# Spacing work on the GpSimd queue between the indirect embedding gathers

A Trainium2 kernel in raw Bass, reviewed for correctness before it was run.

## The reference

~~~python
import numpy as np
import jax
import jax.numpy as jnp
def _softmax(x, axis=-1):
    return jax.nn.softmax(x, axis=axis)
def _gelu(x):
    return jax.nn.gelu(x, approximate=True)
def _silu(x):
    return jax.nn.silu(x)
def _sigmoid(x):
    return jax.nn.sigmoid(x)
def _layernorm(x, axis=-1, eps=1e-05):
    m = jnp.mean(x, axis=axis, keepdims=True)
    v = jnp.var(x, axis=axis, keepdims=True)
    return (x - m) / jnp.sqrt(v + eps)
def _scatter_add(tgt, idx, src, axis=0):
    return tgt.at[idx].add(src)
def _segment_sum(src, seg, n):
    return jax.ops.segment_sum(src, seg, n)
kernel_name = 'mk_dlrm_tower_d1_rec_r8_0f5ca0'
def setup_inputs(seed: int=0):
    np.random.seed(seed)
    _w = jnp.asarray
    def _rec_inputs():
        import jax
        import jax.numpy as jnp
        _tk = jax.random.key(seed)
        ids = jnp.stack([jax.random.randint(jax.random.fold_in(_tk, 200 + f), (512,), 0, v, jnp.int32) for f, v in enumerate([125000, 12500, 1000, 1250, 12500, 1000, 1000, 12500, 1250, 1000, 1250, 1000, 1000, 1000, 1250, 12500, 12500, 1000, 1250, 1250, 12500, 12500, 1000, 1000, 12500, 1000])], axis=1)
        tbl_0 = 0.05 * jax.random.normal(jax.random.fold_in(_tk, 500 + 0), (125000, 128), jnp.float32)
        tbl_1 = 0.05 * jax.random.normal(jax.random.fold_in(_tk, 500 + 1), (12500, 128), jnp.float32)
        tbl_2 = 0.05 * jax.random.normal(jax.random.fold_in(_tk, 500 + 2), (1000, 128), jnp.float32)
        tbl_3 = 0.05 * jax.random.normal(jax.random.fold_in(_tk, 500 + 3), (1250, 128), jnp.float32)
        tbl_4 = 0.05 * jax.random.normal(jax.random.fold_in(_tk, 500 + 4), (12500, 128), jnp.float32)
        tbl_5 = 0.05 * jax.random.normal(jax.random.fold_in(_tk, 500 + 5), (1000, 128), jnp.float32)
        tbl_6 = 0.05 * jax.random.normal(jax.random.fold_in(_tk, 500 + 6), (1000, 128), jnp.float32)
        tbl_7 = 0.05 * jax.random.normal(jax.random.fold_in(_tk, 500 + 7), (12500, 128), jnp.float32)
        tbl_8 = 0.05 * jax.random.normal(jax.random.fold_in(_tk, 500 + 8), (1250, 128), jnp.float32)
        tbl_9 = 0.05 * jax.random.normal(jax.random.fold_in(_tk, 500 + 9), (1000, 128), jnp.float32)
        tbl_10 = 0.05 * jax.random.normal(jax.random.fold_in(_tk, 500 + 10), (1250, 128), jnp.float32)
        tbl_11 = 0.05 * jax.random.normal(jax.random.fold_in(_tk, 500 + 11), (1000, 128), jnp.float32)
        tbl_12 = 0.05 * jax.random.normal(jax.random.fold_in(_tk, 500 + 12), (1000, 128), jnp.float32)
        tbl_13 = 0.05 * jax.random.normal(jax.random.fold_in(_tk, 500 + 13), (1000, 128), jnp.float32)
        tbl_14 = 0.05 * jax.random.normal(jax.random.fold_in(_tk, 500 + 14), (1250, 128), jnp.float32)
        tbl_15 = 0.05 * jax.random.normal(jax.random.fold_in(_tk, 500 + 15), (12500, 128), jnp.float32)
        tbl_16 = 0.05 * jax.random.normal(jax.random.fold_in(_tk, 500 + 16), (12500, 128), jnp.float32)
        tbl_17 = 0.05 * jax.random.normal(jax.random.fold_in(_tk, 500 + 17), (1000, 128), jnp.float32)
        tbl_18 = 0.05 * jax.random.normal(jax.random.fold_in(_tk, 500 + 18), (1250, 128), jnp.float32)
        tbl_19 = 0.05 * jax.random.normal(jax.random.fold_in(_tk, 500 + 19), (1250, 128), jnp.float32)
        tbl_20 = 0.05 * jax.random.normal(jax.random.fold_in(_tk, 500 + 20), (12500, 128), jnp.float32)
        tbl_21 = 0.05 * jax.random.normal(jax.random.fold_in(_tk, 500 + 21), (12500, 128), jnp.float32)
        tbl_22 = 0.05 * jax.random.normal(jax.random.fold_in(_tk, 500 + 22), (1000, 128), jnp.float32)
        tbl_23 = 0.05 * jax.random.normal(jax.random.fold_in(_tk, 500 + 23), (1000, 128), jnp.float32)
        tbl_24 = 0.05 * jax.random.normal(jax.random.fold_in(_tk, 500 + 24), (12500, 128), jnp.float32)
        tbl_25 = 0.05 * jax.random.normal(jax.random.fold_in(_tk, 500 + 25), (1000, 128), jnp.float32)
        _rk = jax.random.fold_in(_tk, 7)
        r_dense_features = -0.000520686 + 1.00062 * jax.random.normal(jax.random.fold_in(_rk, 101), (512, 128), jnp.float32)
        W_top1 = 0.0405887 * jax.random.normal(jax.random.fold_in(_tk, 801), (607, 512), jnp.float32)
        W_top2 = 0.0441942 * jax.random.normal(jax.random.fold_in(_tk, 802), (512, 256), jnp.float32)
        W_top3 = 0.0625 * jax.random.normal(jax.random.fold_in(_tk, 803), (256, 1), jnp.float32)
        b_top1 = jnp.zeros((512,), jnp.float32)
        b_top2 = jnp.zeros((256,), jnp.float32)
        return (r_dense_features, ids, tbl_0, tbl_1, tbl_2, tbl_3, tbl_4, tbl_5, tbl_6, tbl_7, tbl_8, tbl_9, tbl_10, tbl_11, tbl_12, tbl_13, tbl_14, tbl_15, tbl_16, tbl_17, tbl_18, tbl_19, tbl_20, tbl_21, tbl_22, tbl_23, tbl_24, tbl_25, W_top1, b_top1, W_top2, b_top2, W_top3)
    r_dense_features, ids, tbl_0, tbl_1, tbl_2, tbl_3, tbl_4, tbl_5, tbl_6, tbl_7, tbl_8, tbl_9, tbl_10, tbl_11, tbl_12, tbl_13, tbl_14, tbl_15, tbl_16, tbl_17, tbl_18, tbl_19, tbl_20, tbl_21, tbl_22, tbl_23, tbl_24, tbl_25, W_top1, b_top1, W_top2, b_top2, W_top3 = _rec_inputs()
    def _L0_rec_setup():
        import jax, jax.numpy as jnp
        import numpy as np
        B, F, D = (2048, 26, 128)
        key = jax.random.key(seed)
        k1, k2 = jax.random.split(key)
        dense_features = jax.random.normal(k1, (B, D), dtype=jnp.float32)
        sparse_values = jax.random.normal(k2, (B, F, D), dtype=jnp.float32)
        return {'dense_features': dense_features, 'sparse_values': sparse_values}
    _L0_rec_all = _L0_rec_setup()
    _L0_rec_in = {k: v for k, v in _L0_rec_all.items() if k in ()}
    del _L0_rec_all
    return {'r_dense_features': r_dense_features, 'ids': ids, 'tbl_0': tbl_0, 'tbl_1': tbl_1, 'tbl_2': tbl_2, 'tbl_3': tbl_3, 'tbl_4': tbl_4, 'tbl_5': tbl_5, 'tbl_6': tbl_6, 'tbl_7': tbl_7, 'tbl_8': tbl_8, 'tbl_9': tbl_9, 'tbl_10': tbl_10, 'tbl_11': tbl_11, 'tbl_12': tbl_12, 'tbl_13': tbl_13, 'tbl_14': tbl_14, 'tbl_15': tbl_15, 'tbl_16': tbl_16, 'tbl_17': tbl_17, 'tbl_18': tbl_18, 'tbl_19': tbl_19, 'tbl_20': tbl_20, 'tbl_21': tbl_21, 'tbl_22': tbl_22, 'tbl_23': tbl_23, 'tbl_24': tbl_24, 'tbl_25': tbl_25, 'W_top1': W_top1, 'b_top1': b_top1, 'W_top2': W_top2, 'b_top2': b_top2, 'W_top3': W_top3}
def reference(r_dense_features, ids, tbl_0, tbl_1, tbl_2, tbl_3, tbl_4, tbl_5, tbl_6, tbl_7, tbl_8, tbl_9, tbl_10, tbl_11, tbl_12, tbl_13, tbl_14, tbl_15, tbl_16, tbl_17, tbl_18, tbl_19, tbl_20, tbl_21, tbl_22, tbl_23, tbl_24, tbl_25, W_top1, b_top1, W_top2, b_top2, W_top3):
    import jax
    import jax.numpy as jnp
    def _L0_rec_ref(dense_features, sparse_values):
        import jax, jax.numpy as jnp
        import numpy as np
        B, F, D = (2048, 26, 128)
        sd = jnp.einsum('bfd,bd->bf', sparse_values, dense_features)
        ss = jnp.einsum('bfd,bgd->bfg', sparse_values, sparse_values)
        iu, ju = jnp.triu_indices(F, k=1)
        pairs = ss[:, iu, ju]
        return jnp.concatenate([dense_features, sd, pairs], axis=1)
    e = jnp.stack([tbl_0[ids[:, 0]], tbl_1[ids[:, 1]], tbl_2[ids[:, 2]], tbl_3[ids[:, 3]], tbl_4[ids[:, 4]], tbl_5[ids[:, 5]], tbl_6[ids[:, 6]], tbl_7[ids[:, 7]], tbl_8[ids[:, 8]], tbl_9[ids[:, 9]], tbl_10[ids[:, 10]], tbl_11[ids[:, 11]], tbl_12[ids[:, 12]], tbl_13[ids[:, 13]], tbl_14[ids[:, 14]], tbl_15[ids[:, 15]], tbl_16[ids[:, 16]], tbl_17[ids[:, 17]], tbl_18[ids[:, 18]], tbl_19[ids[:, 19]], tbl_20[ids[:, 20]], tbl_21[ids[:, 21]], tbl_22[ids[:, 22]], tbl_23[ids[:, 23]], tbl_24[ids[:, 24]], tbl_25[ids[:, 25]]], axis=1)
    z = _L0_rec_ref(r_dense_features, e)
    z = z.reshape(z.shape[0], -1)
    h = jnp.concatenate([z, r_dense_features], axis=1)
    h = jnp.maximum(h @ W_top1 + b_top1, 0.0)
    h = jnp.maximum(h @ W_top2 + b_top2, 0.0)
    y = h @ W_top3
    return y
_drawn_inputs = setup_inputs
def setup_inputs(seed=0):
    import zlib
    import numpy as np
    out = dict(_drawn_inputs(seed))
    spreads = {'b_top1': (0.0, 0.1), 'b_top2': (0.0, 0.1)}
    factors = {}
    for name, (base, spread) in spreads.items():
        noise = np.random.default_rng([zlib.crc32(name.encode()), seed]).standard_normal(out[name].shape)
        drawn = base * np.exp(spread * noise) if base else spread * noise
        out[name] = jnp.asarray(drawn.astype(out[name].dtype))
    for name, factor in factors.items():
        out[name] = (out[name] * factor).astype(out[name].dtype)
    return out
~~~

## The kernel before

This version passed the check below.

~~~python
from contextlib import ExitStack
import concourse.bass as bass
from concourse import mybir
from concourse.alu_op_type import AluOpType as ALU
P = 128
B = 512
ROWS = [125000, 12500, 1000, 1250, 12500, 1000, 1000, 12500, 1250, 1000, 1250, 1000, 1000, 1000,
        1250, 12500, 12500, 1000, 1250, 1250, 12500, 12500, 1000, 1000, 12500, 1000]
F = len(ROWS)
D = 128
H1, H2 = 512, 256
BT = B // P
SEL_ROWS = 1000
SEL = [f for f in range(F) if ROWS[f] == SEL_ROWS][:8]
GAT = [f for f in range(F) if f not in SEL]
NS, NG = len(SEL), len(GAT)
SK = 8
SP = SEL_ROWS // SK
AK = 2
VK = SK - AK
OH = 6
OA = 2
PB = 3
VP = 32
NV = F + 1
COLS = 28
DENSE_AT, SEL_AT, GAT_AT = 0, 1, 1 + NS
VECTOR_OF = [0] + [1 + f for f in SEL] + [1 + f for f in GAT]
TWICE = VP - NV
QV = 4
QUADS = (NG + QV - 1) // QV
GP = P // 4
NEAR, RUN, FAR = 19, 13, 8
FAR_FIRST = (NEAR * VP - 2, NEAR * VP + NEAR + 1)
PAIRS = NEAR * RUN + 2 * FAR * FAR
KC = 3
CR = PAIRS // KC
KH = H1 // P
MH = H2 // P
BANK = 512
TR, IDS, IDS_A, GRAM = 0, 2, 4, 6
Z_BANK, H1_BANKS, H2_BANK = 2, (3, 5), 4
WARM = 10
def dlrm_tower(nc, x, ids, ids_sel, tables, w_pairs, w_dense, w2, small, y):
    fp32 = mybir.dt.float32
    fp32r = mybir.dt.float32r
    u32 = mybir.dt.uint32
    i32 = mybir.dt.int32
    ACT = mybir.ActivationFunctionType
    with ExitStack() as ctx:
        def sb(name, shape, dt=fp32):
            return ctx.enter_context(nc.sbuf_tensor(name, shape, dt))
        def sem(name):
            return ctx.enter_context(nc.semaphore(name))
        ids_sb = sb("ids_sb", [P, BT, F], u32)
        ids_raw = sb("ids_raw", [NS, B], i32)
        ids_f = sb("ids_f", [P, B], fp32r)
        pick = sb("pick", [P, NS, SP], fp32r)
        x_sb = sb("x_sb", [P, B])
        emb = sb("emb", [P, BT, NG, D])
        row_int = sb("row_int", [P, SK], i32)
        row_no = sb("row_no", [P, SK])
        row_neg = sb("row_neg", [P, SK])
        part = sb("part", [P, PB, SK * D])
        table_hi = sb("table_hi", [P, 2, SK, D], fp32r)
        table_lo = sb("table_lo", [P, 2, SK, D], fp32r)
        onehot = sb("onehot", [P, OH, B], fp32r)
        onehot_a = sb("onehot_a", [P, OA, B], fp32r)
        vecs = sb("vecs", [P, B, VP])
        gram = sb("gram", [P, 2, COLS * VP])
        picked = sb("picked", [P, 2, PAIRS])
        pairs = sb("pairs", [P, BT, KC, P])
        wp = sb("wp", [P, KC, H1])
        wd_two = sb("wd_two", [P, 2, H1])
        wd = sb("wd", [P, H1])
        w2_sb = sb("w2_sb", [P, KH, H2])
        small_sb = sb("small_sb", [P, KH + 2 * MH])
        h1 = sb("h1", [P, BT, KH, P])
        h2 = sb("h2", [P, BT, MH, P])
        y_sb = sb("y_sb", [1, B])
        ident = sb("ident", [P, P])
        zeros = sb("zeros", [P, B], mybir.dt.bfloat16)
        ps = ctx.enter_context(nc.psum_tensor("ps", [P, 8 * BANK], fp32))
        def bank(b, n=1):
            return ps[:, b * BANK:(b + n) * BANK]
        b1_sb = small_sb[:, 0:KH]
        b2_sb = small_sb[:, KH:KH + MH]
        w3_sb = small_sb[:, KH + MH:KH + 2 * MH]
        first_ids_in = sem("first_ids_in")
        ids_in = sem("ids_in")
        ids_sel_in = sem("ids_sel_in")
        x_in = sem("x_in")
        part_in = [sem(f"part_in{i}") for i in range(PB)]
        weights_in = sem("weights_in")
        emb_in = [[sem(f"emb_in{t}_{q}") for q in range(QUADS)] for t in range(BT)]
        ident_step = sem("ident_step")
        pick_ready = sem("pick_ready")
        zeros_ready = sem("zeros_ready")
        ids_f_zero = sem("ids_f_zero")
        ids_f_ready = sem("ids_f_ready")
        row_int_ready = sem("row_int_ready")
        row_no_ready = sem("row_no_ready")
        row_neg_ready = sem("row_neg_ready")
        wd_ready = sem("wd_ready")
        ids_spread = sem("ids_spread")
        ids_spread_a = sem("ids_spread_a")
        hi_ready = sem("hi_ready")
        lo_ready = sem("lo_ready")
        onehot_ready = sem("onehot_ready")
        distance_ready = sem("distance_ready")
        onehot_a_ready = sem("onehot_a_ready")
        onehot_used = sem("onehot_used")
        sel_kept = sem("sel_kept")
        dense_kept = sem("dense_kept")
        quad_transposed = sem("quad_transposed")
        quad_kept = sem("quad_kept")
        gram_done = sem("gram_done")
        gram_kept = sem("gram_kept")
        picked_ready = sem("picked_ready")
        pairs_done = sem("pairs_done")
        pairs_kept = sem("pairs_kept")
        h1_done = sem("h1_done")
        h1_kept_act = sem("h1_kept_act")
        h1_kept_dve = sem("h1_kept_dve")
        h2_done = sem("h2_done")
        h2_kept_act = sem("h2_kept_act")
        h2_kept_dve = sem("h2_kept_dve")
        y_done = sem("y_done")
        y_kept = sem("y_kept")
        y_out = sem("y_out")
        def quad(q):
            return range(q * QV, min(NG, q * QV + QV))
        def dve_onehot_use(c):
            return c // VK * SK + c % VK + 1
        def act_onehot_use(c):
            return c // AK * SK + VK + c % AK + 1
        def h2_place(m):
            return bank(Z_BANK)[:, KC * P:(KC + 1) * P] if m else bank(H2_BANK)[:, 0:P]
        block = ctx.enter_context(nc.Block())
        @block.sync
        def _(sp):
            def load_table(n):
                if n >= PB:
                    sp.wait_ge(hi_ready, n - PB + 1)
                    sp.wait_ge(lo_ready, n - PB + 1)
                sp.dma_start(part[0:SP, n % PB, :].rearrange("p (k d) -> p k d", k=SK),
                             tables[SEL[n]].rearrange("(p k) d -> p k d", k=SK)).then_inc(part_in[n % PB], 16)
            def load_gather_ids(t0, t1, loaded):
                sp.dma_start(ids_sb[:, t0:t1, :],
                             ids[t0 * P:t1 * P, :].rearrange("(t p) f -> p t f", p=P)).then_inc(loaded, 16)
            load_gather_ids(0, 1, first_ids_in)
            sp.dma_start(ids_raw[:, :], ids_sel).then_inc(ids_sel_in, 16)
            load_table(0)
            load_table(1)
            load_gather_ids(1, BT, ids_in)
            sp.dma_start(x_sb[:, :], x).then_inc(x_in, 16)
            for n in range(2, NS):
                load_table(n)
            sp.dma_start(wp[:, :, :], w_pairs.rearrange("k p n -> p k n")).then_inc(weights_in, 16)
            sp.dma_start(wd_two[:, :, :], w_dense.rearrange("a p n -> p a n")).then_inc(weights_in, 16)
            sp.dma_start(w2_sb[:, :, :], w2.rearrange("(k p) n -> p k n", p=P)).then_inc(weights_in, 16)
            sp.dma_start(small_sb[:, :], small).then_inc(weights_in, 16)
            for t in range(BT):
                sp.wait_ge(y_kept, t + 1)
                sp.dma_start(y[t * P:(t + 1) * P, :].rearrange("n a -> a n"),
                             y_sb[:, t * P:(t + 1) * P]).then_inc(y_out, 16)
            sp.wait_ge(y_out, 16 * BT)
        @block.gpsimd
        def _(pool):
            pool.iota(row_int[:, :], pattern=[[1, SK]], base=0, channel_multiplier=SK).then_inc(row_int_ready, 1)
            pool.memset(ident[:, :], 0.0).then_inc(ident_step, 1)
            pool.wait_ge(ident_step, 1)
            pool.affine_select(out=ident[:, :], in_=ident[:, :], compare_op=ALU.not_equal, fill=1.0,
                               base=0, pattern=[[-1, P]], channel_multiplier=1).then_inc(ident_step, 1)
            for t in range(BT):
                pool.wait_ge(ids_in if t else first_ids_in, 16)
                for i, f in enumerate(GAT):
                    pool.indirect_dma_start(
                        out=emb[:, t, i, :], out_offset=None, in_=tables[f],
                        in_offset=bass.IndirectOffsetOnAxis(ap=ids_sb[:, t, f:f + 1], axis=0),
                    ).then_inc(emb_in[t][i // QV], 16)
        @block.tensor
        def _(pe):
            def spread_ids(n):
                if n == 0:
                    pe.wait_ge(ids_f_ready, 1)
                    pe.wait_ge(pick_ready, 1)
                if n >= 2:
                    pe.wait_ge(onehot_ready, (n - 1) * VK)
                nc.tensor.matmul(bank(IDS + n % 2)[0:SP, :], pick[:, n, :], ids_f[:, :],
                                 start=True, stop=True).then_inc(ids_spread, 1)
                if n >= 2:
                    pe.wait_ge(distance_ready, (n - 1) * AK)
                nc.tensor.matmul(bank(IDS_A + n % 2)[0:SP, :], pick[:, n, :], ids_f[:, :],
                                 start=True, stop=True).then_inc(ids_spread_a, 1)
            def select(n):
                pe.wait_ge(hi_ready, n + 1)
                pe.wait_ge(lo_ready, n + 1)
                if n >= 2:
                    pe.wait_ge(sel_kept, n - 1)
                for k in range(SK):
                    if k < VK:
                        pe.wait_ge(onehot_ready, n * VK + k + 1)
                        hot = onehot[0:SP, (n * VK + k) % OH, :]
                    else:
                        c = n * AK + k - VK
                        pe.wait_ge(onehot_a_ready, c + 1)
                        hot = onehot_a[0:SP, c % OA, :]
                    out = bank(GRAM + n % 2)
                    nc.tensor.matmul(out, table_hi[0:SP, n % 2, k, :], hot, start=(k == 0), stop=False)
                    nc.tensor.matmul(out, table_lo[0:SP, n % 2, k, :], hot,
                                     start=False, stop=(k == SK - 1)).then_inc(onehot_used, 1)
            def transpose_quad(n):
                t, q = divmod(n, QUADS)
                if n == 0:
                    pe.wait_ge(ident_step, 2)
                pe.wait_ge(emb_in[t][q], 16 * len(quad(q)))
                if n >= 2:
                    pe.wait_ge(quad_kept, n - 1)
                for i, v in enumerate(quad(q)):
                    last = nc.tensor.transpose(bank(TR + n % 2)[:, i * P:(i + 1) * P], emb[:, t, v, :], ident[:, :])
                last.then_inc(quad_transposed, 1)
            def gram_tile(t):
                pe.wait_ge(quad_kept, (t + 1) * QUADS)
                if t == 0:
                    pe.wait_ge(dense_kept, 1)
                    pe.wait_ge(sel_kept, NS)
                else:
                    pe.wait_ge(gram_kept, 2 * t)
                for g in range(GP):
                    for s in range(4):
                        c = t * P + s * GP + g
                        last = nc.tensor.matmul(
                            ps[s * VP:(s + 1) * VP, GRAM * BANK + g * VP:GRAM * BANK + g * VP + COLS],
                            vecs[:, c, :], vecs[:, c, 0:COLS], start=True, stop=True)
                last.then_inc(gram_done, 1)
            def transpose_pairs(t):
                pe.wait_ge(picked_ready, 3 * (t + 1))
                if t:
                    pe.wait_ge(pairs_kept, t)
                    pe.wait_ge(h2_kept_dve, t)
                for k in range(KC):
                    last = nc.tensor.transpose(bank(Z_BANK)[0:CR, k * P:(k + 1) * P],
                                               picked[:, t % 2, k * CR:(k + 1) * CR], ident[:, :])
                last.then_inc(pairs_done, 1)
            def layer1(t):
                if t == 0:
                    pe.wait_ge(x_in, 16)
                    pe.wait_ge(weights_in, 64)
                    pe.wait_ge(wd_ready, 1)
                else:
                    pe.wait_ge(h1_kept_act, KH // 2 * t)
                    pe.wait_ge(h1_kept_dve, KH // 2 * t)
                outs = [bank(H1_BANKS[n // 2])[:, n % 2 * P:(n % 2 + 1) * P] for n in range(KH)]
                for n in range(KH):
                    nc.tensor.matmul(outs[n], wd[:, n * P:(n + 1) * P], x_sb[:, t * P:(t + 1) * P],
                                     start=(n % 2 == 0), stop=False)
                pe.wait_ge(pairs_kept, t + 1)
                for n in range(KH):
                    for k in range(KC):
                        last = nc.tensor.matmul(outs[n], wp[0:CR, k, n * P:(n + 1) * P], pairs[0:CR, t, k, :],
                                                start=False, stop=(k == KC - 1 and n % 2 == 1))
                    if n % 2:
                        last.then_inc(h1_done, 1)
            def layer2(t):
                pe.wait_ge(h1_kept_act, KH // 2 * (t + 1))
                pe.wait_ge(h1_kept_dve, KH // 2 * (t + 1))
                if t:
                    pe.wait_ge(y_kept, t)
                for m in range(MH):
                    out = h2_place(m)
                    for k in range(KH):
                        last = nc.tensor.matmul(out, w2_sb[:, k, m * P:(m + 1) * P], h1[:, t, k, :],
                                                start=(k == 0), stop=(k == KH - 1))
                    last.then_inc(h2_done, 1)
            def layer3(t):
                pe.wait_ge(h2_kept_act, t + 1)
                pe.wait_ge(h2_kept_dve, t + 1)
                for m in range(MH):
                    last = nc.tensor.matmul(bank(H2_BANK)[0:1, 2 * P:3 * P], w3_sb[:, m:m + 1], h2[:, t, m, :],
                                            start=(m == 0), stop=(m == MH - 1))
                last.then_inc(y_done, 1)
            pe.wait_ge(zeros_ready, 1)
            for _ in range(WARM):
                nc.tensor.matmul(bank(GRAM), zeros[:, 0:P], zeros[:, :], start=True, stop=True)
            spread_ids(0)
            for n in range(NS):
                if n + 1 < NS:
                    spread_ids(n + 1)
                select(n)
                transpose_quad(n)
            gram_tile(0)
            transpose_quad(8)
            transpose_quad(9)
            transpose_pairs(0)
            layer1(0)
            gram_tile(1)
            layer2(0)
            transpose_quad(10)
            transpose_quad(11)
            transpose_pairs(1)
            layer3(0)
            layer1(1)
            transpose_quad(12)
            layer2(1)
            transpose_quad(13)
            layer3(1)
            transpose_quad(14)
            gram_tile(2)
            transpose_quad(15)
            transpose_pairs(2)
            layer1(2)
            transpose_quad(16)
            layer2(2)
            transpose_quad(17)
            layer3(2)
            transpose_quad(18)
            transpose_quad(19)
            gram_tile(3)
            transpose_pairs(3)
            layer1(3)
            layer2(3)
            layer3(3)
        @block.scalar
        def _(act):
            def split_hi(n):
                if n >= 2:
                    act.wait_ge(onehot_used, SK * (n - 1))
                act.wait_ge(part_in[n % PB], 16 * (n // PB + 1))
                act.activation(table_hi[0:SP, n % 2, :, :], part[0:SP, n % PB, :].rearrange("p (k d) -> p k d", k=SK),
                               ACT.Copy).then_inc(hi_ready, 1)
            def one_hots(n):
                if n == 0:
                    act.wait_ge(row_neg_ready, 1)
                act.wait_ge(ids_spread_a, n + 1)
                for k in range(VK, SK):
                    c = n * AK + k - VK
                    if c >= OA:
                        act.wait_ge(onehot_used, act_onehot_use(c - OA))
                    hot = onehot_a[0:SP, c % OA, :]
                    act.activation(hot, bank(IDS_A + n % 2)[0:SP, :], ACT.Abs,
                                   bias=row_neg[0:SP, k:k + 1]).then_inc(distance_ready, 1)
                    act.wait_ge(distance_ready, c + 1)
                    act.activation(hot, hot.bitcast(fp32), ACT.Relu,
                                   bias=1.0, scale=-1.0).then_inc(onehot_a_ready, 1)
            def keep_vectors(place, src, kept):
                if place < TWICE:
                    act.activation(vecs[:, :, place:place + NV + 1:NV],
                                   src.rearrange("p (c a) -> p c a", a=1).broadcast_to([P, B, 2]),
                                   ACT.Copy).then_inc(kept, 1)
                else:
                    act.activation(vecs[:, :, place], src, ACT.Copy).then_inc(kept, 1)
            def keep_selected(n):
                act.wait_ge(onehot_used, SK * (n + 1))
                keep_vectors(SEL_AT + n, bank(GRAM + n % 2), sel_kept)
            def keep_quad(n):
                t, q = divmod(n, QUADS)
                act.wait_ge(quad_transposed, n + 1)
                v = quad(q)
                dst = vecs[:, t * P:(t + 1) * P, GAT_AT + v[0]:GAT_AT + v[-1] + 1]
                src = bank(TR + n % 2)[:, 0:len(v) * P].rearrange("p (v c) -> p c v", v=len(v))
                act.activation(dst, src, ACT.Copy).then_inc(quad_kept, 1)
            def pick_near(t):
                act.wait_ge(gram_kept, 2 * t + 1)
                if t >= 2:
                    act.wait_ge(pairs_done, t - 1)
                src = gram[:, t % 2, 1:1 + NEAR * (VP + 1)].rearrange("p (w a) -> p w a", w=NEAR)[:, :, 0:RUN]
                act.activation(picked[:, t % 2, 0:NEAR * RUN].rearrange("p (w a) -> p w a", w=NEAR), src,
                               ACT.Copy).then_inc(picked_ready, 1)
            def pick_far(t):
                act.wait_ge(gram_kept, 2 * t + 2)
                dst = picked[:, t % 2, NEAR * RUN:PAIRS].rearrange("p (b w a) -> p b w a", b=2, w=FAR)
                for b, first in enumerate(FAR_FIRST):
                    src = gram[:, t % 2, first:first + FAR * (VP + 1)].rearrange("p (w a) -> p w a", w=FAR)[:, :, 0:FAR]
                    act.activation(dst[:, b, :, :], src, ACT.Copy).then_inc(picked_ready, 1)
            def keep_pairs(t):
                act.wait_ge(pairs_done, t + 1)
                act.activation(pairs[0:CR, t, :, :].rearrange("p k c -> p (k c)"), bank(Z_BANK)[0:CR, 0:KC * P],
                               ACT.Copy).then_inc(pairs_kept, 1)
            def keep_h1(t):
                act.wait_ge(h1_done, 2 * t + 1)
                for n in range(KH // 2):
                    act.activation(h1[:, t, n, :], bank(H1_BANKS[0])[:, n * P:(n + 1) * P], ACT.Relu,
                                   bias=b1_sb[:, n:n + 1]).then_inc(h1_kept_act, 1)
            def keep_h2(t):
                act.wait_ge(h2_done, 2 * t + 1)
                act.activation(h2[:, t, 0, :], h2_place(0), ACT.Relu, bias=b2_sb[:, 0:1]).then_inc(h2_kept_act, 1)
            def keep_y(t):
                act.wait_ge(y_done, t + 1)
                act.activation(y_sb[:, t * P:(t + 1) * P], bank(H2_BANK)[0:1, 2 * P:3 * P],
                               ACT.Copy).then_inc(y_kept, 1)
            split_hi(0)
            one_hots(0)
            split_hi(1)
            for n in range(NS):
                if n + 1 < NS:
                    one_hots(n + 1)
                if n == 0:
                    act.wait_ge(x_in, 16)
                    keep_vectors(DENSE_AT, x_sb[:, :], dense_kept)
                keep_selected(n)
                if n + 2 < NS:
                    split_hi(n + 2)
                keep_quad(n)
            keep_quad(8)
            keep_quad(9)
            pick_near(0)
            pick_far(0)
            keep_pairs(0)
            act.wait_ge(weights_in, 64)
            keep_h1(0)
            keep_h2(0)
            keep_quad(10)
            keep_quad(11)
            pick_near(1)
            pick_far(1)
            keep_pairs(1)
            keep_y(0)
            keep_h1(1)
            keep_quad(12)
            keep_h2(1)
            keep_quad(13)
            keep_y(1)
            keep_quad(14)
            keep_quad(15)
            pick_near(2)
            pick_far(2)
            keep_pairs(2)
            keep_h1(2)
            keep_quad(16)
            keep_h2(2)
            keep_quad(17)
            keep_y(2)
            keep_quad(18)
            keep_quad(19)
            pick_near(3)
            pick_far(3)
            keep_pairs(3)
            keep_h1(3)
            keep_h2(3)
            keep_y(3)
        @block.vector
        def _(dve):
            def split_lo(n):
                dve.wait_ge(hi_ready, n + 1)
                if n >= 2:
                    dve.wait_ge(onehot_used, SK * (n - 1))
                dve.tensor_tensor(table_lo[0:SP, n % 2, :, :], part[0:SP, n % PB, :].rearrange("p (k d) -> p k d", k=SK),
                                  table_hi[0:SP, n % 2, :, :].bitcast(fp32), ALU.subtract).then_inc(lo_ready, 1)
            def one_hots(n):
                dve.wait_ge(ids_spread, n + 1)
                for k in range(VK):
                    if (n, k) == (0, 3):
                        split_lo(0)
                    c = n * VK + k
                    if c >= OH:
                        dve.wait_ge(onehot_used, dve_onehot_use(c - OH))
                    dve.tensor_scalar(onehot[0:SP, c % OH, :], bank(IDS + n % 2)[0:SP, :], row_no[0:SP, k:k + 1], None,
                                      ALU.is_equal).then_inc(onehot_ready, 1)
            def keep_gram(t):
                dve.wait_ge(gram_done, t + 1)
                if t >= 2:
                    dve.wait_ge(picked_ready, 3 * (t - 1))
                for w in (slice(0, NEAR), slice(NEAR, COLS)):
                    dve.transpose(gram[:, t % 2, w.start * VP:w.stop * VP].rearrange("p (w i) -> p w i", i=VP),
                                  bank(GRAM, 2).rearrange("p (g w) -> p w g", w=VP)[:, w, :]).then_inc(gram_kept, 1)
            def keep_h1(t):
                dve.wait_ge(h1_done, 2 * t + 2)
                for n in range(KH // 2, KH):
                    dve.tensor_scalar(h1[:, t, n, :], bank(H1_BANKS[1])[:, n % 2 * P:(n % 2 + 1) * P],
                                      b1_sb[:, n:n + 1], 0.0, ALU.add, ALU.max).then_inc(h1_kept_dve, 1)
            def keep_h2(t):
                dve.wait_ge(h2_done, 2 * t + 2)
                dve.tensor_scalar(h2[:, t, 1, :], h2_place(1), b2_sb[:, 1:2], 0.0,
                                  ALU.add, ALU.max).then_inc(h2_kept_dve, 1)
            dve.memset(zeros[:, :], 0.0).then_inc(zeros_ready, 1)
            dve.memset(ids_f[:, :].bitcast(fp32), 0.0).then_inc(ids_f_zero, 1)
            dve.wait_ge(row_int_ready, 1)
            dve.tensor_copy(row_no[:, :], row_int[:, :]).then_inc(row_no_ready, 1)
            dve.tensor_scalar(row_neg[:, :], row_int[:, :], -1.0, None, ALU.mult).then_inc(row_neg_ready, 1)
            dve.wait_ge(ident_step, 2)
            dve.tensor_copy(pick[:, :, :], ident[:, 0:NS].rearrange("p (n a) -> p n a", a=1).broadcast_to(
                [P, NS, SP])).then_inc(pick_ready, 1)
            dve.wait_ge(ids_f_zero, 1)
            dve.wait_ge(ids_sel_in, 16)
            dve.tensor_copy(ids_f[0:NS, :], ids_raw[:, :]).then_inc(ids_f_ready, 1)
            dve.wait_ge(row_no_ready, 1)
            for n in range(NS):
                one_hots(n)
                if n + 1 < NS:
                    split_lo(n + 1)
            dve.wait_ge(weights_in, 64)
            dve.tensor_tensor(wd[:, :], wd_two[:, 0, :], wd_two[:, 1, :], ALU.add).then_inc(wd_ready, 1)
            keep_gram(0)
            keep_h1(0)
            keep_gram(1)
            keep_h2(0)
            keep_h1(1)
            keep_h2(1)
            for t in range(2, BT):
                keep_gram(t)
                keep_h1(t)
                keep_h2(t)
def pair_rows():
    import numpy as np
    zero = 607
    vector_at = [VECTOR_OF[p % NV] for p in range(VP)]
    rows = np.full((KC, P), zero)
    taken = set()
    near = [1 + w * (VP + 1) + a for w in range(NEAR) for a in range(RUN)]
    far = [first + w * (VP + 1) + a for first in FAR_FIRST for w in range(FAR) for a in range(FAR)]
    for n, z in enumerate(near + far):
        w, i = divmod(z, VP)
        a, b = sorted((vector_at[w], vector_at[i]))
        if a == b or (a, b) in taken:
            continue
        taken.add((a, b))
        rows[n // CR, n % CR] = D + b - 1 if a == 0 else D + F + (a - 1) * F - a * (a - 1) // 2 + (b - a - 1)
    assert len(taken) == NV * (NV - 1) // 2
    return rows
def kernel(**inputs):
    import numpy as np
    import concourse.bacc as bacc
    from concourse.bass_utils import run_bass_kernel_spmd
    nc = bacc.Bacc("TRN2", target_bir_lowering=False, num_devices=1)
    w1 = np.asarray(inputs["W_top1"])
    padded = np.concatenate([w1, np.zeros((1, H1), w1.dtype)])
    small = np.concatenate([np.asarray(inputs["b_top1"]).reshape(KH, P), np.asarray(inputs["b_top2"]).reshape(MH, P),
                            np.asarray(inputs["W_top3"]).reshape(MH, P)]).T
    data = {"x": np.asarray(inputs["r_dense_features"]).T, "ids": inputs["ids"],
            "ids_sel": np.asarray(inputs["ids"])[:, SEL].T}
    data.update({f"tbl_{f}": inputs[f"tbl_{f}"] for f in range(F)})
    data.update(w_pairs=padded[pair_rows()], w_dense=np.stack([w1[:D], w1[-D:]]),
                w2=inputs["W_top2"], small=small)
    arrays, aps = {}, {}
    for name, value in data.items():
        a = np.ascontiguousarray(value)
        arrays[f"in_{name}"] = a.view(np.uint32) if name == "ids" else a
        a = arrays[f"in_{name}"]
        aps[name] = nc.dram_tensor(f"in_{name}", a.shape, mybir.dt.from_np(a.dtype), kind="ExternalInput").ap()
    y = nc.dram_tensor("out_y", (B, 1), mybir.dt.float32, kind="ExternalOutput").ap()
    dlrm_tower(nc, aps["x"], aps["ids"], aps["ids_sel"], [aps[f"tbl_{f}"] for f in range(F)], aps["w_pairs"],
               aps["w_dense"], aps["w2"], aps["small"], y)
    r = run_bass_kernel_spmd(nc, [arrays], core_ids=[0])
    return r.results[0]["out_y"]
~~~

## The change

The kernel issues 72 indirect gathers from the GpSimd queue, 18 tables for each of four batch tiles. The change puts a small fill of a scratch tile after each gather, so that gathers are issued at a steadier pace and the table and weight loads on the sync queue can interleave with them on the shared DMA engines. The scratch tile `spacer` holds nothing that is read, and the fills report on their own semaphore, `spaced`. The results of the tower are meant to stay the same.

~~~diff
--- before.py
+++ after.py
@@ -40,8 +40,9 @@
 BANK = 512
 TR, IDS, IDS_A, GRAM = 0, 2, 4, 6
 Z_BANK, H1_BANKS, H2_BANK = 2, (3, 5), 4
 WARM = 10
+SPACER = 128
 def dlrm_tower(nc, x, ids, ids_sel, tables, w_pairs, w_dense, w2, small, y):
     fp32 = mybir.dt.float32
     fp32r = mybir.dt.float32r
     u32 = mybir.dt.uint32
@@ -78,8 +79,9 @@
         h1 = sb("h1", [P, BT, KH, P])
         h2 = sb("h2", [P, BT, MH, P])
         y_sb = sb("y_sb", [1, B])
         ident = sb("ident", [P, P])
+        spacer = sb("spacer", [P, SPACER])
         zeros = sb("zeros", [P, B], mybir.dt.bfloat16)
         ps = ctx.enter_context(nc.psum_tensor("ps", [P, 8 * BANK], fp32))
         def bank(b, n=1):
             return ps[:, b * BANK:(b + n) * BANK]
@@ -94,8 +96,9 @@
         weights_in = sem("weights_in")
         emb_in = [[sem(f"emb_in{t}_{q}") for q in range(QUADS)] for t in range(BT)]
         ident_step = sem("ident_step")
         pick_ready = sem("pick_ready")
+        spaced = sem("spaced")
         zeros_ready = sem("zeros_ready")
         ids_f_zero = sem("ids_f_zero")
         ids_f_ready = sem("ids_f_ready")
         row_int_ready = sem("row_int_ready")
@@ -178,8 +181,9 @@
                     pool.indirect_dma_start(
                         out=emb[:, t, i, :], out_offset=None, in_=tables[f],
                         in_offset=bass.IndirectOffsetOnAxis(ap=ids_sb[:, t, f:f + 1], axis=0),
                     ).then_inc(emb_in[t][i // QV], 16)
+                    pool.memset(spacer[:, :], 0.0).then_inc(spaced, 1)
         @block.tensor
         def _(pe):
             def spread_ids(n):
                 if n == 0:
~~~

## The check

The check is the build for the chip, then a run in the instruction-level simulator with its race detector on. The run must end, and the outputs must be finite and agree with the reference within bounds. The ways it can end:

A. it passes
B. a data race: two accesses to the same memory (SBUF, PSUM or DRAM) that nothing orders, a PSUM bank conflict among them
C. a semaphore race: a wait that different increments can meet, or an increment or clear that is not ordered with a wait and can change what the wait sees
D. deadlock or hang: instructions wait on each other for ever, whether the build finds the cycle, the simulator stops, or the run times out
E. NaN or inf turns up in an output or on the way
F. wrong values: finite, but they differ from the reference by more than the check allows
G. a read of memory that was never written or still holds another tile's data, or an access out of bounds
H. the build refuses the kernel: no space, an operand or instruction that the hardware rules do not allow, or a check of the builder such as low-precision accumulation
I. the chip stops the program with an error

## The review, before the run

The change adds one SBUF tensor, one semaphore and one instruction inside the gather loop. Everything else matches the version that passed.

**Space.** The SBUF tensors before the change sum to about 206,712 bytes per partition. The largest are `vecs` at 65,536, `emb` at 36,864, and `part` and `onehot` at 12,288 each. `spacer` adds 128 × 4 = 512 bytes, giving about 207,224. The Trainium skill's SBUF page leaves about 208 KiB (212,992 bytes) after the descriptor scratch, so it fits with small padding.

**Semaphore count.** Roughly 63 semaphores become 64, under the 256 on the core, of which some are reserved.

**Operand rules.** The memset is fp32, 128 partitions, in SBUF, on GpSimd. The kernel already uses that form for `ident`. No PSUM operand is involved.

**Semaphore `spaced`.** It receives 18 × 4 = 72 increments of 1. Nothing waits on it anywhere, so no wait can be met by the wrong increment and no wait can starve. It also orders nothing.

**Gathers.** `emb[:, t, i, :]` is written once per (t, i). Each `emb_in[t][i // QV]` still receives 16 per gather: four gathers for quads 0 to 3 and two for quad 4. `transpose_quad` waits for `16 * len(quad(q))`, which is 64 or 32. The memset increments a different semaphore, so these counts are unchanged. `ids_sb` is still guarded by `pool.wait_ge(ids_in if t else first_ids_in, 16)`.

**Deadlock.** In the gather loop GpSimd waits only on DMA loads that the sync queue issues early. `load_gather_ids(1, BT, ids_in)` comes before any `load_table` that waits. The new instruction adds no wait, so no cycle is possible.

**Downstream timing.** Gathers may arrive later. PSUM sharing stays ordered by semaphores:
- Banks `TR` wait on `quad_kept`.
- Banks `GRAM` wait on `sel_kept` and `gram_kept`.
- Bank `Z_BANK` waits on `pairs_kept` and `h2_kept_dve`.
- Bank `H2_BANK` waits on `y_kept` and `h2_kept_act`.

None of these relies on the gathers being fast.

**Uninitialised reads and numerics.** `spacer` is never read, and only 0.0 is written to it. No output value depends on it.

**Buffer `spacer`: the least trusted place.** All 72 trips execute `pool.memset(spacer[:, :], 0.0).then_inc(spaced, 1)` on the same 128 × 512 bytes. Between memset k and memset k+1 stands only an indirect DMA on another buffer or, at a tile boundary, also a wait on `ids_in`. That wait concerns a load. No `pool.wait_ge(spaced, k)` exists, so 71 consecutive pairs are write-after-write on identical bytes with only queue order between them.

The Trainium skill's GPSIMD page says that completion gates whoever waits on the instruction's semaphore and does not hold back the next Pool instruction. On the chip, core k writes the same 16 partitions both times with the same zeros, so the value is harmless. A happens-before checker looks at accesses, not values.

The old code treats this pattern with care off the tensor engine:
- `pool.wait_ge(ident_step, 1)` stands between the memset of `ident` and `affine_select`.
- `dve.wait_ge(ids_f_zero, 1)` stands between the memset of `ids_f` and a vector copy over part of it, a pure same-engine write-after-write.
- Reused slots of `onehot`, `onehot_a`, `table_lo`, `gram` and `picked` all have a wait that orders the previous write.

An unguarded repeat is the `WARM` loop into `bank(GRAM)`. It is on TensorE, whose matmuls complete in program order, so it does not prove the same leniency for GpSimd. The open question is whether the detector accepts queue order for two GpSimd writes. No line of the kernel closes it.

Chances: A 0.34, B 0.60, C 0.01, D 0.01, E 0.00, F 0.01, G 0.01, H 0.02, I 0.00.

Forecast: B

## The result

The version failed with a data race.

~~~text
RaceCondition: Single-core race (core 0)
WRITE(spacer) without proper synchronization with prior op WRITE(spacer) which is Pool instruction #10, but this WRITE is only synchronized with Pool instructions through #7.
Prior Instruction I-99 :  PL Memset out=[dt.float32@spacer_set:[[128, 128], [1, 128]]] mode=Const constant=0  update:S[spaced]++1
Current Instruction I-103 :  PL Memset out=[dt.float32@spacer_set:[[128, 128], [1, 128]]] mode=Const constant=0  update:S[spaced]++1
~~~

## The repair

A later version passed the same check. Against the failing version:

~~~diff
--- before.py
+++ after.py
@@ -182,6 +182,8 @@
                         out=emb[:, t, i, :], out_offset=None, in_=tables[f],
                         in_offset=bass.IndirectOffsetOnAxis(ap=ids_sb[:, t, f:f + 1], axis=0),
                     ).then_inc(emb_in[t][i // QV], 16)
+                    if t or i:
+                        pool.wait_ge(spaced, t * NG + i)
                     pool.memset(spacer[:, :], 0.0).then_inc(spaced, 1)
         @block.tensor
         def _(pe):
~~~

## Why

**The fault.** The change puts `pool.memset(spacer[:, :], 0.0).then_inc(spaced, 1)` inside the loop `for i, f in enumerate(GAT)`, itself inside `for t in range(BT)`. With `NG` = 18 and `BT` = 4 it executes 72 times. Every execution writes the same 128 partitions × 128 fp32 elements of `spacer`, and there is only one such tensor.

Each memset increments `spaced`, but the failing version never waits on that semaphore. Between two memsets the GpSimd queue holds only an `indirect_dma_start` into `emb`. At a tile boundary it also holds `pool.wait_ge(ids_in if t else first_ids_in, 16)`, which is met by a load on the sync queue. Neither says that the earlier memset has finished.

**How the message comes about.** The tool names two `PL Memset` instructions with the same output pattern, `[[128, 128], [1, 128]]` on `spacer_set`, each updating `S[spaced]++1`. The first is Pool instruction #10. When the second writes, its known completions on Pool reach only #7. Its place behind #10 in the queue does not count as completion, so the pair is an unordered write after write. That both write zeros plays no part in the report.

**The repair.** The lines that remove the race are:

- `if t or i:` skips the first trip, which has no earlier memset.
- `pool.wait_ge(spaced, t * NG + i)` stands directly before the memset.

At trip (t, i) exactly t × 18 + i memsets precede it in the queue. Trip (0, 1) waits for 1, trip (1, 0) for 18, and the last trip (3, 17) for 71. Each memset adds 1 and nothing else touches `spaced`. The value can be reached only when every earlier memset has completed, so each wait has one meaning. All the increments it needs come from earlier in the same queue, so it cannot deadlock.

This is a real ordering of the writes and does not merely quiet the tool. The two lines are the whole repair, and that version passed. The gathers, their `emb_in` counts, the PSUM banks and all other engines are unchanged and had no part in the fault.

Removing the memset, `spacer` and `spaced` would also remove the race, since it restores the version that passed.

**Not settled.** The run stopped at the pair in the message. The other 70 consecutive pairs have the same shape, and the repair covers them, but the failing run did not report them. Whether the spacing helped the timing is not shown.

## On a chip

Harm to the result is unlikely: `spacer` is never read, both writes carry the same zeros, and by the GPSIMD page of the Trainium skill each core serves the same 16 partitions in every instruction, so the colliding bytes belong to one core. That page does say a completion does not hold back the next Pool instruction, and that a Pool instruction reading partitions another core wrote in the preceding one can read stale bytes, so a missing wait of this kind can matter where the bytes are read. No chip run is shown.

## The review in hindsight

The review was right, in both the cause and the letter. The deciding step was to follow `spaced` from its 72 increments to its waits and find none: "No `pool.wait_ge(spaced, k)` exists, so 71 consecutive pairs are write-after-write on identical bytes with only queue order between them."

Two further steps kept that from being dismissed. It saw that harmless values do not help, since a checker "looks at accesses, not values". It also compared the new line with `pool.wait_ge(ident_step, 1)` and `dve.wait_ge(ids_f_zero, 1)`, where the same kernel waits between same-engine accesses to one tensor.

It refused to take the unguarded `WARM` loop on TensorE as a licence for GpSimd. The runs bear this out: the version with that loop passed, and the GpSimd repeat was reported. The doubt it left open, whether the detector accepts queue order for two GpSimd writes, was answered by the run.

## What to carry to other kernels

When a change adds an instruction to a loop, check its output buffer against its own previous trip, even if the buffer is scratch that nobody reads and the value never changes. In hand-synchronised code, two GpSimd writes to the same bytes need a wait that proves the first one complete or an explicit drain between them; an increment that no wait consumes orders nothing. When adding that wait, count how many increments precede it on each trip, as `t * NG + i` does, and leave out the first trip.
